# A change to a kernel

A Trainium2 kernel in Tile for eight cores. Each change is traced through the code before it is run; then its result is given, and at the end why.

## The inputs

From the reference program:

~~~python
kernel_name = 'mk_prb_d1_jaxref_r4_d07222'
~~~

The reference program's inputs, by name, type and shape, before any split over the cores:

~~~text
L0_attn_h_t: bfloat16 [8, 1024, 256]
L0_attn_W_DQ: bfloat16 [256, 32]
L0_attn_b_DQ: bfloat16 [32]
L0_attn_W_UQ: bfloat16 [32, 1024]
L0_attn_b_UQ: bfloat16 [1024]
L0_attn_W_DKV: bfloat16 [256, 32]
L0_attn_b_DKV: bfloat16 [32]
L0_attn_W_UK: bfloat16 [32, 1024]
L0_attn_b_UK: bfloat16 [1024]
L0_attn_W_UV: bfloat16 [32, 1024]
L0_attn_b_UV: bfloat16 [1024]
L0_attn_W_QR: bfloat16 [32, 256]
L0_attn_b_QR: bfloat16 [256]
L0_attn_W_KR: bfloat16 [256, 32]
L0_attn_b_KR: bfloat16 [32]
L0_attn_W_O: bfloat16 [1024, 256]
L0_attn_b_O: bfloat16 [256]
L0_ffn_g_info: bfloat16 [12, 2, 256]
L0_ffn_W_qkv: bfloat16 [256, 768]
L0_ffn_W_proj: bfloat16 [256, 256]
L0_ffn_b_proj: bfloat16 [256]
~~~

## The kernel

This version passes the check below. Parts that the changes do not touch are left out, as marked.

~~~python
import math
import concourse.bass as bass
import concourse.tile as tile
from concourse import mybir
from concourse.masks import make_identity
F32 = mybir.dt.float32
F16 = mybir.dt.float16
BF16 = mybir.dt.bfloat16
I32 = mybir.dt.int32
AF = mybir.ActivationFunctionType
ALU = mybir.AluOpType
AX = mybir.AxisListType
NT = 8
NH = 8
FH = 16
SCALE = 1.0 / math.sqrt(160.0)
EPS = 1e-5
EB = 20
SHIFT = 20.0
SLOT = 904.0
def input_shard_spec():
    return {"L0_attn_h_t": (("core_a", "core_b", "hbm"), None, None)}
def kernel(tc, ins, outs):
    nc = tc.nc
    I = lambda n: ins["L0_attn_" + n]
    J = lambda n: ins["L0_ffn_" + n]
    out = outs[0]
    import contextlib
    with contextlib.ExitStack() as st:
        cp = st.enter_context(tc.sbuf_pool(name="const", bufs=1))
        wp = st.enter_context(tc.sbuf_pool(name="work", bufs=2))
        ep = st.enter_context(tc.sbuf_pool(name="ep", bufs=1))
        ps_s = st.enter_context(tc.psum_pool(name="ps_s", bufs=2))
        ps_m = st.enter_context(tc.psum_pool(name="ps_m", bufs=2))
        ps_a = st.enter_context(tc.psum_pool(name="ps_a", bufs=2))
        PE, ACT, DVE = mybir.EngineType.PE, mybir.EngineType.Activation, mybir.EngineType.DVE
        first = contextlib.ExitStack()
        first.enter_context(tc.manual_schedule(engines={PE, ACT}))
        def psm(shape, dt=F32):
            return ps_m.tile(shape, dt, tag="mx", name="mx")
        def psa(shape, dt=F32):
            return ps_a.tile(shape, dt, tag="acc", name="acc")
        x_sb = cp.tile([128, NT, 256], BF16, name="x_sb")
        xv = I("h_t")[0].rearrange("(p n) d -> p n d", n=NT)
        nc.sync.dma_start(out=x_sb[:, 0:2, :], in_=xv[:, 0:2, :])
        nc.scalar.dma_start(out=x_sb[:, 2:4, :], in_=xv[:, 2:4, :])
        nc.sync.dma_start(out=x_sb[:, 4:6, :], in_=xv[:, 4:6, :])
        nc.scalar.dma_start(out=x_sb[:, 6:8, :], in_=xv[:, 6:8, :])
        eps_t = cp.tile([128, 1], F32, name="eps_t")
        nc.vector.memset(eps_t[:], EPS)
        warm = cp.tile([128, 1], F32, name="warm")
        nc.scalar.activation(out=warm[:], in_=eps_t[:], func=AF.Sqrt)
        wt0 = ep.tile([128, 2, 1024], BF16, tag="E", bufs=EB, name="wt0")
        wt1 = ep.tile([128, 2, 1024], BF16, tag="E", bufs=EB, name="wt1")
        wuq, wuk, wuv, wqr = wt0[0:33, 0, :], wt0[0:32, 1, :], wt1[0:33, 0, :], wt1[0:33, 1, 0:256]
        nc.scalar.dma_start(out=wuq[0:32, :], in_=I("W_UQ")[:, :])
        nc.scalar.dma_start(out=wuq[32:33, :], in_=I("b_UQ").rearrange("(o d) -> o d", o=1))
        nc.scalar.dma_start(out=wuk[:, :], in_=I("W_UK")[:, :])
        nc.scalar.dma_start(out=wuv[0:32, :], in_=I("W_UV")[:, :])
        nc.scalar.dma_start(out=wuv[32:33, :], in_=I("b_UV").rearrange("(o d) -> o d", o=1))
        nc.scalar.dma_start(out=wqr[0:32, :], in_=I("W_QR")[:, :])
        nc.scalar.dma_start(out=wqr[32:33, :], in_=I("b_QR").rearrange("(o d) -> o d", o=1))
        wqkv = cp.tile([128, 2, 768], BF16, name="wqkv")
        nc.sync.dma_start(out=wqkv[:], in_=J("W_qkv").rearrange("(k p) d -> p k d", p=128))
        wcat = cp.tile([128, 2, 160], BF16, name="wcat")
        for i, n in enumerate(("W_DKV", "W_KR", "W_DKV", "W_KR", "W_DQ")):
            nc.sync.dma_start(out=wcat[:, :, 32 * i:32 * i + 32], in_=I(n).rearrange("(k p) d -> p k d", p=128))
        qg = cp.tile([128, 256], BF16, name="qg")
        nc.sync.dma_start(out=qg[:], in_=J("g_info")[0, 0:1, :].broadcast_to([128, 256]))
        bkv = cp.tile([128, 1], BF16, name="bkv")
        for i, n in enumerate(("b_DKV", "b_KR", "b_DKV", "b_KR")):
            nc.sync.dma_start(out=bkv[32 * i:32 * i + 32, :], in_=I(n).rearrange("(d o) -> d o", o=1))
        bdq = cp.tile([32, 1], BF16, name="bdq")
        nc.sync.dma_start(out=bdq[:], in_=I("b_DQ").rearrange("(d o) -> d o", o=1))
        bkvr = cp.tile([1, 32], BF16, name="bkvr")
        nc.sync.dma_start(out=bkvr[:], in_=I("b_DKV").rearrange("(o d) -> o d", o=1))
        wo = ep.tile([128, NH, 256], BF16, tag="E", bufs=EB, name="wo")
        nc.sync.dma_start(out=wo[:], in_=I("W_O").rearrange("(h p) d -> p h d", p=128))
        wpj = cp.tile([128, 2, 256], BF16, name="wpj")
        nc.sync.dma_start(out=wpj[:], in_=J("W_proj").rearrange("(k p) d -> p k d", p=128))
        brow = cp.tile([1, 2, 256], BF16, name="brow")
        nc.sync.dma_start(out=brow[:, 0, :], in_=I("b_O").rearrange("(o d) -> o d", o=1))
        nc.sync.dma_start(out=brow[:, 1, :], in_=J("b_proj").rearrange("(o d) -> o d", o=1))
        id16 = cp.tile([128, 128], F16, name="id16")
        make_identity(nc, id16[:])
        wqp = cp.tile([128, 2, 2, FH, 32], BF16, name="wqp")
        nc.gpsimd.memset(wqp[:].bitcast(F32), 0.0)
        idb = cp.tile([128, 128], BF16, name="idb")
        make_identity(nc, idb[:])
        id32 = cp.tile([128, 128], F32, name="id32")
        make_identity(nc, id32[:])
        ones = cp.tile([1, 128], F16, name="ones")
        nc.vector.memset(ones[:], 1.0)
        oneb = cp.tile([1, 128], BF16, name="oneb")
        nc.vector.memset(oneb[:], 1.0)
        mEO = cp.tile([128, 2], F32, name="mEO")
# ... lines 97 to 99 left out
        mv = cp.tile([128, NT, 2], F32, name="mv")
        std = cp.tile([128, NT], F32, name="std")
        rstd = cp.tile([128, NT], F32, name="rstd")
        nmr = cp.tile([128, NT], F32, name="nmr")
        xn = ep.tile([128, NT, 256], F16, tag="E", bufs=EB, name="xn")
        xnT = cp.tile([128, 2, 1024], F16, name="xnT")
        for n in range(NT):
            stt = wp.tile([128, 6], F32, tag="bn", bufs=4, name="bn")
            nc.vector.bn_stats(out=stt[:], in_=x_sb[:, n, :])
            nc.vector.bn_aggr(out=mv[:, n, :], in_=stt[:])
        c1 = cp.tile([128, 1], F32, name="c1")
# ... lines 111 to 113 left out
        cEO = cp.tile([128, 2], F32, name="cEO")
# ... lines 115 to 119 left out
        for n in (0, 1, 2, 3, 4, 5, 6, 7):
            eng = nc.vector if n in (0, 1, 2, 6) else nc.gpsimd
            eng.tensor_scalar(out=xn[:, n, :], in0=x_sb[:, n, :], scalar1=rstd[:, n:n + 1],
                              scalar2=nmr[:, n:n + 1], op0=ALU.mult, op1=ALU.add)
        def wq_pad(g, qk):
            nc.gpsimd.tensor_copy(
                out=wqp[:, qk, :, 4 * g:4 * g + 4, 0:16],
                in_=wqkv[:, :, qk * 256 + 64 * g:qk * 256 + 64 * g + 64].rearrange("p k (h d) -> p k h d", d=16))
        wq_pad(0, 1)
        wq_pad(0, 0)
        uqT = cp.tile([128, NH, 34], BF16, name="uqT")
        ukT = cp.tile([128, NH, 34], BF16, name="ukT")
        uvT = cp.tile([128, NH, 34], BF16, name="uvT")
        aw = cp.tile([33, NH, 64], F16, name="aw")
        nw = cp.tile([128, 2, 256], F16, name="nw")
        biasb = cp.tile([128, 256], F16, name="biasb")
        def f_wT(src, dst, r):
            p = psa([128, NH, 34], BF16)
            for h in range(NH):
                nc.tensor.transpose(out=p[:, h, 0:r], in_=src[0:r, h * 128:(h + 1) * 128], identity=idb[0:r, 0:r])
            nc.scalar.copy(out=dst[:, :, 0:r], in_=p[:, :, 0:r])
        def f_aw():
            p = psm([33, NH, 32])
            for h in range(NH):
                nc.tensor.matmul(out=p[:, h, :], lhsT=uqT[:, h, 0:33], rhs=ukT[:, h, 0:32], start=True, stop=True)
            nc.vector.tensor_scalar(out=aw[:, :, 0:32], in0=p[:], scalar1=SCALE, scalar2=None, op0=ALU.mult)
            nc.gpsimd.tensor_scalar(out=aw[:, :, 32:64], in0=wqr[0:33, 0:256].rearrange("p (h d) -> p h d", d=32),
                                    scalar1=SCALE, scalar2=0.0, op0=ALU.mult, op1=ALU.add)
        def f_nw(c):
            p = psm([128, 256])
            for j in range(4):
                h = 4 * c + j
                nc.tensor.matmul(out=p[32 * j:32 * j + 32, :], lhsT=uvT[:, h, 0:32], rhs=wo[:, h, :],
                                 start=True, stop=True)
            nc.vector.tensor_copy(out=nw[:, c, :], in_=p[:])
        def f_biasb():
            p = psm([128, 256])
            for h in range(NH):
                nc.tensor.matmul(out=p[:], lhsT=uvT[:, h, 32:33].broadcast_to([128, 128]), rhs=wo[:, h, :], start=(h == 0),
                                 stop=False)
            for i in range(2):
                nc.tensor.matmul(out=p[:], lhsT=oneb[:], rhs=brow[:, i, :], start=False, stop=(i == 1))
            nc.vector.tensor_copy(out=biasb[:], in_=p[:])
        def tr_quarter(u):
            pt = psm([128, 2, 256], F16)
            for j in range(2):
                for k in range(2):
                    nc.tensor.transpose(out=pt[:, k, j * 128:(j + 1) * 128],
                                        in_=xn[:, 2 * u + j, k * 128:(k + 1) * 128], identity=id16[:])
            nc.vector.tensor_copy(out=xnT[:, :, u * 256:(u + 1) * 256], in_=pt[:])
        qT = cp.tile([128, 4, 1024], F16, name="qT")
        kE = cp.tile([128, 4, 1024], F16, name="kE")
        kO = cp.tile([128, 4, 1024], F16, name="kO")
        def ffn_qk(g, qk, lo, w, act=False, dst=None, pool=psm, pm=False):
            sl = slice(lo, lo + w)
            q_, e_, o_ = dst or (qT[:, g, :], kE[:, g, :], kO[:, g, :])
            p = pool([128, 512])
            for k in range(2):
                nc.tensor.matmul(out=p[:, 0:w], lhsT=wqp[:, qk, k, 4 * g:4 * g + 4, :], rhs=xnT[:, k, sl],
                                 start=(k == 0), stop=(k == 1))
            if qk == 0:
                nc.vector.tensor_scalar(out=q_[:, sl], in0=p[:, 0:w], scalar1=c1[:], scalar2=None, op0=ALU.add)
            else:
                if pm:
                    kt = wp.tile([128, 256], F16, tag="kt", name="kt")
                    nc.vector.tensor_copy(out=kt[:], in_=p[:, 0:w])
                    for i, o in enumerate((e_, o_)):
                        nc.gpsimd.tensor_scalar(out=o[:, sl], in0=kt[:], scalar1=mEO[:, i:i + 1],
                                                scalar2=cEO[:, i:i + 1], op0=ALU.mult, op1=ALU.add)
                    return
                nc.vector.tensor_scalar(out=e_[:, sl], in0=p[:, 0:w], scalar1=mEO[:, 0:1], scalar2=cEO[:, 0:1],
                                        op0=ALU.mult, op1=ALU.add)
                if act:
                    nc.scalar.activation(out=o_[:, sl], in_=p[:, 0:w], func=AF.Identity, scale=mEO[:, 1:2],
                                         bias=cEO[:, 1:2])
                else:
                    nc.vector.tensor_scalar(out=o_[:, sl], in0=p[:, 0:w], scalar1=mEO[:, 1:2], scalar2=cEO[:, 1:2],
                                            op0=ALU.mult, op1=ALU.add)
        stage = {}
        def f_up(qk, u):
            if not stage:
                stage[0] = ep.tile([128, 2, 1024], F16, tag="E", bufs=EB, name="stage")
            p = psm([128, 256])
            for k in range(2):
                nc.tensor.matmul(out=p[:], lhsT=wqkv[:, k, qk * 256 + 128:qk * 256 + 256], rhs=xnT[:, k, u * 256:u * 256 + 256],
                                 start=(k == 0), stop=(k == 1))
            nc.vector.tensor_copy(out=stage[0][:, qk, u * 256:u * 256 + 256], in_=p[:])
        def f_fill():
            for t, a in ((kE, cEO[:, 0:1]), (kO, cEO[:, 1:2]), (qT, c1[:])):
                for g in (2, 3):
                    nc.gpsimd.tensor_scalar(out=t[:, g, :], in0=xnT[:, 0, :], scalar1=0.0, scalar2=a, op0=ALU.mult, op1=ALU.add)
        def f_sc(qk):
            for h in range(8):
                t = qT if qk == 0 else kO if h % 2 else kE
                j = 32 * (h % 4)
                nc.sync.dma_start(out=t[j:j + 16, 2 + h // 4, :], in_=stage[0][16 * h:16 * h + 16, qk, :])
        def quarter(u):
            tr_quarter(u)
            f_wT(wuq, uqT, 33)
            f_wT(wuk, ukT, 32)
            ffn_qk(0, 1, 256 * u, 256, act=(u == 0))
            ffn_qk(0, 0, 256 * u, 256)
            f_wT(wuv, uvT, 33)
        def ffn_block(chunks):
            return [("f", g, c, kp, eo) for g in range(4) for c in chunks for kp in range(4) for eo in range(2)]
        def mla_block(q0, nq):
            nk = 512 // nq
            return [("m", q0, nq, hp, k0, nk) for hp in range(4) for k0 in range(0, NT, nk)]
        seq = (ffn_block((0, 1)) + ffn_block((2,)) + mla_block(0, 256) + ffn_block((3,))[:16] + mla_block(256, 256) +
               ffn_block((3,))[16:] + mla_block(512, 256) + mla_block(768, 128) + mla_block(896, 128))
        E = {}
        S = {}
        def s_half(m):
            if m % 2 == 0:
                E[m // 2] = ep.tile([128, 2, 1024], BF16, tag="E", bufs=EB, name="E")
            et = E[m // 2]
            chain = seq[m][0] == "m" and seq[m][2] == 256 and seq[m][4] >= 4
            if not chain:
                S[m % 2] = ps_s.tile([128, 1024], F32, tag="s", name="s")
            sc = S[m % 2]
            if seq[m][0] == "f":
                _, g, c, kp, eo = seq[m]
                kk = kE if eo == 0 else kO
                v = sc[:].rearrange("p (j b q) -> p j b q", j=2, b=2)
                for b in range(2):
                    kb = 2 * kp + b
                    for j in range(2):
                        nc.tensor.matmul(out=v[:, j, b, :], lhsT=kk[64 * j:64 * j + 64, g, kb * 128:(kb + 1) * 128],
                                         rhs=qT[64 * j:64 * j + 64, g, c * 256:(c + 1) * 256], start=True, stop=True)
                nc.scalar.activation(out=et[:, m % 2, :], in_=sc[:], func=AF.Exp, scale=0.25)
            else:
                _, q0, nq, hp, k0, nk = seq[m]
                v = sc[:].rearrange("p (j b q) -> p j b q", j=2, b=nk)
                kk, ko = (kd, 512) if chain else (k2, 0)
                if not chain:
# ... lines 255 to 259 left out
                for i in range(nk):
                    ks = slice((k0 + i) * 128 - ko, (k0 + i + 1) * 128 - ko)
                    for j in range(2):
                        rs = slice(64 * j, 64 * j + 64)
                        nc.tensor.matmul(out=v[:, j, i, :], lhsT=kk[rs, ks], rhs=q2[rs, hp, q0:q0 + nq],
                                         start=False, stop=True, skip_group_check=True)
                nc.scalar.activation(out=et[:, m % 2, :], in_=sc[:], func=AF.Exp)
        accs = {}
        zall = cp.tile([128, 16, 4, 2, 2], F32, name="zall")
        def av_ffn(m):
# ... lines 270 to 289 left out
            if last:
                fa = wp.tile([128, 272], F32, tag="fa", name="fa")
                nc.vector.tensor_copy(out=fa[:], in_=accs["a"][0][:, 0:272])
                ft = wp.tile([128, 272], F32, tag="fs", name="fs")
                nc.vector.tensor_tensor(out=ft[:], in0=accs["a"][1][:, 0:272], in1=fa[:], op=ALU.add)
                fs = ft[:].rearrange("p (h q s d) -> p h q s d", h=4, q=2, s=2)
                z = zall[:, 4 * g + c, :, :, :]
                nc.gpsimd.tensor_copy(out=z, in_=fs[:, :, :, :, 16])
                zc = wp.tile([128, 4, 2, 2], F32, tag="zc", name="zc")
                nc.vector.tensor_scalar(out=zc[:], in0=fs[:, :, :, :, 16], scalar1=1e-30, scalar2=None, op0=ALU.max)
                zr = wp.tile([128, 4, 2, 2], F32, tag="zr", name="zr")
                nc.vector.reciprocal(out=zr[:], in_=zc[:])
                nc.gpsimd.tensor_tensor(out=zr[:], in0=zr[:],
                                        in1=selq[:, None, 2 * c:2 * c + 2, :].broadcast_to([128, 4, 2, 2]), op=ALU.mult)
                o1 = wp.tile([128, 4, 2, 2, 16], F32, tag="o1", name="o1")
                nc.gpsimd.tensor_tensor(out=o1[:], in0=fs[:, :, :, :, 0:16],
                                        in1=zr[:, :, :, :, None].broadcast_to([128, 4, 2, 2, 16]), op=ALU.mult)
                nc.gpsimd.tensor_tensor(
                    out=of[:, 2 * c:2 * c + 2, 64 * g:64 * g + 64].rearrange("p q (h d) -> p h q d", d=16),
                    in0=o1[:, :, :, 0, :], in1=o1[:, :, :, 1, :], op=ALU.add)
            return last
        uns = {}
        def av_mla(m):
# ... lines 313 to 317 left out
            if hp == 0 and k0 == 0:
                uns[q0] = wp.tile([128, 2, 256], F16, tag="un", bufs=5, name="un")
# ... lines 320 to 336 left out
            fa = wp.tile([128, 272], F32, tag="fa", name="fa")
            nc.vector.tensor_copy(out=fa[:, 0:w], in_=accs["a"][0][:, 0:w])
            ft = wp.tile([128, 272], F32, tag="fs", name="fs")
            nc.vector.tensor_tensor(out=ft[:, 0:w], in0=accs["a"][1][:, 0:w], in1=fa[:, 0:w], op=ALU.add)
            fs = ft[:, 0:w].rearrange("p (h q d) -> p h q d", h=4, q=nb)
            zr = wp.tile([128, 4, nb], F32, tag="zr2", name="zr2")
            nc.vector.reciprocal(out=zr[:], in_=fs[:, :, :, 32])
            eng = nc.vector if m == 191 else nc.gpsimd
            eng.tensor_tensor(
                out=uns[q0][:, 0:nb, 128 * hq:128 * hq + 128].rearrange("p q (h d) -> p h q d", d=32),
                in0=fs[:, :, :, 0:32], in1=zr[:, :, :, None].broadcast_to([128, 4, nb, 32]), op=ALU.mult)
            return q0, nb, hq
        def rsqrt(x, shape, tag, eng):
            y = cp.tile(shape, F32, name=tag + "y")
            t = cp.tile(shape, F32, name=tag + "t")
            nc.vector.tensor_scalar(out=y[:].bitcast(I32), in0=x[:].bitcast(I32), scalar1=1, scalar2=None,
                                    op0=ALU.logical_shift_right)
            nc.vector.tensor_scalar(out=y[:].bitcast(I32), in0=y[:].bitcast(I32), scalar1=-1, scalar2=0x5F3759DF,
                                    op0=ALU.mult, op1=ALU.add)
            for _ in range(3):
                eng.tensor_tensor(out=t[:], in0=y[:], in1=y[:], op=ALU.mult)
                eng.tensor_tensor(out=t[:], in0=t[:], in1=x[:], op=ALU.mult)
                eng.tensor_scalar(out=t[:], in0=t[:], scalar1=-0.5, scalar2=1.5, op0=ALU.mult, op1=ALU.add)
                eng.tensor_tensor(out=y[:], in0=y[:], in1=t[:], op=ALU.mult)
            return y
        wg = cp.tile([128, 2, 48], F16, name="wg")
        ss = cp.tile([128, NT, FH], F32, name="ss")
        vraw = cp.tile([128, NT, 256], F16, name="vraw")
        bkvr16 = cp.tile([1, 48], F16, name="bkvr16")
        sims = cp.tile([128, 3, NT], F32, name="sims")
        vm = cp.tile([128, NT, 34], F16, name="vm")
        mall = cp.tile([128, 8, 2], F32, name="mall")
        selk = cp.tile([128, NT, 2], F32, name="selk")
        selq = cp.tile([128, NT, 2], F32, name="selq")
        unsel = cp.tile([128, NT, 2], F32, name="unsel")
        va = cp.tile([128, NT, FH, 2, 17], BF16, name="va")
        of = cp.tile([128, NT, 256], F16, name="of")
        pdt = {}
        sqs = {}
        def f_wg():
            qgf = wp.tile([128, 256], F32, tag="qgf", bufs=1, name="qgf")
            nc.gpsimd.tensor_tensor(out=qgf[:], in0=qg[:], in1=qg[:], op=ALU.mult)
            qss = wp.tile([128, FH], F32, tag="qss", bufs=1, name="qss")
            nc.vector.tensor_reduce(out=qss[:], in_=qgf[:].rearrange("p (h d) -> p h d", d=16), axis=AX.X, op=ALU.add)
            qsr = rsqrt(qss, [128, FH], "qg", nc.vector)
            for k in range(2):
                tmp = wp.tile([128, 256], F32, tag="wgt", name="wgt")
                nc.gpsimd.tensor_tensor(out=tmp[:], in0=wqkv[:, k, 0:256], in1=qg[:], op=ALU.mult)
                tmr = wp.tile([128, FH], F32, tag="wgr", name="wgr")
                nc.vector.tensor_reduce(out=tmr[:], in_=tmp[:].rearrange("p (h d) -> p h d", d=16), axis=AX.X, op=ALU.add)
                nc.vector.tensor_tensor(out=wg[:, k, 0:16], in0=tmr[:], in1=qsr[:], op=ALU.mult)
                nc.gpsimd.tensor_copy(out=wg[:, k, 16:48], in_=wcat[:, k, 0:32])
            nc.vector.memset(bkvr16[:], 0.0)
            nc.vector.tensor_copy(out=bkvr16[:, 16:48], in_=bkvr[:])
        def f_sim(n):
            if n == 0:
                pdt[0] = psa([128, NT, 48])
            pd = pdt[0]
            p = psm([128, 256])
            for k in range(2):
                nc.tensor.matmul(out=p[:], lhsT=xnT[:, k, n * 128:(n + 1) * 128], rhs=wqkv[:, k, 0:256],
                                 start=(k == 0), stop=(k == 1))
            for k in range(2):
                nc.tensor.matmul(out=pd[:, n, :], lhsT=xnT[:, k, n * 128:(n + 1) * 128], rhs=wg[:, k, :],
                                 start=(n == 0 and k == 0), stop=False, skip_group_check=True)
            nc.tensor.matmul(out=pd[:, n, :], lhsT=ones[:, :], rhs=bkvr16[:, :],
                             start=False, stop=(n == NT - 1), skip_group_check=True)
            qv = wp.tile([128, 256], F16, tag="qv", name="qv")
            nc.vector.tensor_copy(out=qv[:], in_=p[:])
            sqs[n] = wp.tile([128, 256], F32, tag="sq", bufs=3, name="sq")
            nc.gpsimd.tensor_tensor(out=sqs[n][:], in0=qv[:], in1=qv[:], op=ALU.mult)
        def f_simr(n):
            nc.vector.tensor_reduce(out=ss[:, n, :], in_=sqs[n][:].rearrange("p (h d) -> p h d", d=16), axis=AX.X,
                                    op=ALU.add)
        def f_v(n):
            p = psm([128, 256])
            for k in range(2):
                nc.tensor.matmul(out=p[:], lhsT=xnT[:, k, n * 128:(n + 1) * 128], rhs=wqkv[:, k, 512:768],
                                 start=(k == 0), stop=(k == 1))
            nc.vector.tensor_copy(out=vraw[:, n, :], in_=p[:])
        rns = []
        def f_simq():
            rns.append(rsqrt(ss, [128, NT, FH], "rn", nc.gpsimd))
        def f_simx():
            pd = pdt[0]
            cs = cp.tile([128, NT, FH], F32, name="cs")
            nc.vector.tensor_tensor(out=cs[:], in0=pd[:, :, 0:16], in1=rns[0][:], op=ALU.mult)
            nc.vector.tensor_reduce(out=sims[:, 2, :], in_=cs[:], axis=AX.X, op=ALU.add)
            nc.vector.tensor_copy(out=sims[:, 0, :], in_=sims[:, 2, :])
            nc.vector.tensor_scalar(out=sims[:, 1, :], in0=sims[:, 2, :], scalar1=-1.0, scalar2=None, op0=ALU.mult)
            nc.vector.memset(sims[0:1, 0:2, 0:5], -1e30)
            mm = cp.tile([128, 2], F32, name="mm")
# ... lines 429 to 434 left out
        mg = cp.tile([128, 2], F32, name="mg")
        m22 = cp.tile([2, 2], F32, name="m22")
        ones32 = cp.tile([2, 128], F32, name="ones32")
        mp = {}
        def f_mask0():
            nc.vector.tensor_reduce(out=mg[:], in_=mall[:].rearrange("p r f -> p f r"), axis=AX.X, op=ALU.max)
        def f_mask1():
            pt = psm([2, 128])
            nc.tensor.transpose(out=pt[:], in_=mg[:], identity=id32[:])
            m2 = cp.tile([2, 1], F32, name="m2")
            nc.vector.tensor_reduce(out=m2[:], in_=pt[:], axis=AX.X, op=ALU.max)
            nc.vector.tensor_scalar(out=m22[:], in0=id32[0:2, 0:2], scalar1=m2[:], scalar2=None, op0=ALU.mult)
        def f_mask2():
            pt = psm([128, 2])
            nc.tensor.matmul(out=pt[:], lhsT=ones32[:], rhs=m22[:], start=True, stop=True)
            ma = cp.tile([128, 2], F32, name="ma")
            nc.vector.tensor_copy(out=ma[:], in_=pt[:])
            thr = cp.tile([128, 1], F32, name="thr")
# ... lines 453 to 460 left out
            for n in range(NT):
                nc.gpsimd.tensor_copy(out=va[:, n, :, :, 16], in_=selk[:, n, None, :].broadcast_to([128, FH, 2]))
                for s in range(2):
                    eng = nc.vector if (s == 0 and (n < 2 or n % 2 == 0)) or (s == 1 and n < 1) else nc.gpsimd
                    eng.tensor_scalar(out=va[:, n, :, s, 0:16],
                                      in0=vraw[:, n, :].rearrange("p (h d) -> p h d", d=16),
                                      scalar1=selk[:, n, s:s + 1], scalar2=0.0, op0=ALU.mult, op1=ALU.add)
            nc.vector.tensor_scalar(out=unsel[:], in0=selq[:], scalar1=0.25, scalar2=None, op0=ALU.is_lt)
        k2 = cp.tile([128, 1024], F16, name="k2")
        kd = cp.tile([128, 512], F16, name="kd")
        oneK = cp.tile([128, 128], F16, name="oneK")
        mq = cp.tile([128, 4, 512], F16, name="mq")
        cq = cp.tile([33, 1024], F16, name="cq")
        q2 = cp.tile([128, 4, 1024], F16, name="q2")
        def f_memsets():
            nc.gpsimd.memset(ones32[:], 1.0)
            nc.gpsimd.memset(cq[32:33, :], 1.0)
            nc.gpsimd.memset(oneK[:].bitcast(F32), 0.0)
            for j in range(2):
                nc.gpsimd.memset(oneK[64 * j:64 * j + 1, :], 1.0)
            for i in range(4):
                nc.gpsimd.memset(mq[:, i, :].bitcast(F32), 0.0)
            nc.gpsimd.memset(vm[:, :, 32:34], 1.0)
        def f_k(u):
            sl = slice(u * 256, (u + 1) * 256)
            p = psm([128, 256])
            for k in range(2):
                nc.tensor.matmul(out=p[:], lhsT=wcat[:, k, 0:128], rhs=xnT[:, k, sl], start=(k == 0), stop=(k == 1))
            nc.vector.tensor_scalar(out=k2[:, sl], in0=p[:], scalar1=bkv[:], scalar2=None, op0=ALU.add)
            if u >= 2:
                so = slice((u - 2) * 256, (u - 1) * 256)
                nc.vector.scalar_tensor_tensor(out=kd[:, so], in0=p[:], scalar=bkv[:], in1=k2[:, so], op0=ALU.add,
                                               op1=ALU.subtract)
        def f_c(u):
            sl = slice(u * 256, (u + 1) * 256)
            p = psm([32, 256])
            for k in range(2):
                nc.tensor.matmul(out=p[:], lhsT=wcat[:, k, 128:160], rhs=xnT[:, k, sl], start=(k == 0), stop=(k == 1))
            nc.vector.tensor_scalar(out=cq[0:32, sl], in0=p[:], scalar1=bdq[:], scalar2=None, op0=ALU.add)
        def f_q(hp, c):
            sl = slice(c * 256, (c + 1) * 256)
            p = psm([128, 256])
            nc.tensor.matmul(out=p[:], lhsT=aw[:, 2 * hp:2 * hp + 2, :], rhs=cq[:, sl], start=True, stop=True)
            nc.vector.tensor_copy(out=q2[:, hp, sl], in_=p[:])
        nmT = cp.tile([NH, 512], F16, name="nmT")
        nmq = {}
        def f_max(qb, hp, t):
            if qb not in nmq:
                nmq[qb] = wp.tile([128, NH, 2], F32, tag="nm2", name="nm2")
            nm2 = nmq[qb]
            qs, ts = slice(qb * 128, qb * 128 + 128), slice(t * 512, (t + 1) * 512)
            ps = {}
            for j in range(2):
                ps[j] = psm([128, 512])
                rs = slice(64 * j, 64 * j + 64)
                nc.tensor.matmul(out=ps[j][:], lhsT=q2[rs, hp, qs], rhs=k2[rs, ts], start=True, stop=True)
            for j in range(2):
                nc.vector.tensor_reduce(out=nm2[:, 2 * hp + j, t:t + 1], in_=ps[j][:], axis=AX.X, op=ALU.max, negate=True)
        nms = {}
        def f_nm(qb):
            nms[qb] = wp.tile([128, NH], F16, tag="nm", name="nm")
            with nc.allow_low_precision(reason="softmax shift rounded to fp16"):
                nc.vector.tensor_reduce(out=nms[qb][:], in_=nmq[qb][:], axis=AX.X, op=ALU.min)
        def f_maxT(qb):
            pt = psm([NH, 128], F16)
            nc.tensor.transpose(out=pt[:], in_=nms[qb][:], identity=id16[:])
            nc.vector.tensor_copy(out=nmT[:, qb % 4 * 128:qb % 4 * 128 + 128], in_=pt[:])
        def f_maxD(c):
            dl = slice(c % 2 * 256, c % 2 * 256 + 256)
            for hp in range(4):
                for j in range(2):
                    nc.sync.dma_start(out=mq[64 * j:64 * j + 1, hp, dl], in_=nmT[2 * hp + j:2 * hp + j + 1, dl])
        flag = cp.tile([1, 1], I32, name="flag")
        gd = {}
        def f_guard1():
            g1 = ep.tile([128, 4, 256], F32, tag="E", bufs=EB, name="g1")
# ... lines 537 to 546 left out
            ok = cp.tile([128, 1], F32, name="ok")
            nc.vector.tensor_reduce(out=ok[:], in_=a, axis=AX.X, op=ALU.min)
            gd["ok"] = ok
        def f_guard2():
            pt = psm([1, 128])
            nc.tensor.transpose(out=pt[:], in_=gd["ok"][:], identity=id32[:])
            mn = cp.tile([1, 1], F32, name="mn")
            nc.vector.tensor_reduce(out=mn[:], in_=pt[:], axis=AX.X, op=ALU.min)
            nc.vector.tensor_scalar(out=flag[:], in0=mn[:], scalar1=0.5, scalar2=None, op0=ALU.is_lt)
        def f_guard3():
            bad = nc.values_load(flag[0:1, 0:1], engines=(mybir.EngineType.PE, mybir.EngineType.Activation,
                                                          mybir.EngineType.DVE))
            with tc.If(bad > 0, preferred_fallthrough_block=False):
                pA, pB = psm([128, 512]), psm([128, 512])
                mb = ep.tile([128, 2, 1024], BF16, tag="E", bufs=EB, name="mb")
                sm = ep.tile([128, 1024], F32, tag="E", bufs=EB, name="fsm")
                ee = ep.tile([128, 2, 1024], F16, tag="E", bufs=EB, name="fe")
                w = wp.tile([128, 128], F32, tag="fbw", bufs=1, name="fbw")
                sc = wp.tile([128, 4], F32, tag="fsc", bufs=1, name="fsc")
                o0 = wp.tile([128, 16], F32, tag="fo0", bufs=1, name="fo0")
# ... lines 567 to 572 left out
                for g in range(4):
                    for j in range(4):
# ... lines 575 to 577 left out
                        for n in range(NT):
                            for s in range(2):
                                for t, p in enumerate((pA, pB)):
# ... lines 581 to 583 left out
                                    nc.vector.tensor_tensor(out=sm[:, ts], in0=p[:], in1=mb[:, s, ts], op=ALU.add)
                                nc.vector.tensor_reduce(out=sc[:, 0:1], in_=sm[:], axis=AX.X, op=ALU.max)
                                nc.vector.tensor_scalar(out=sc[:, 1:2], in0=sc[:, 0:1], scalar1=-0.25, scalar2=None,
                                                        op0=ALU.mult)
                                nc.scalar.activation(out=ee[:, 0, :], in_=sm[:], func=AF.Exp, scale=0.25,
                                                     bias=sc[:, 1:2], accum_out=sc[:, 2:3])
                                pt = pA[:].bitcast(F16)
                                for k in range(NT):
# ... lines 592 to 594 left out
                                for k in range(NT):
                                    nc.tensor.matmul(out=pB[:, 0:16], lhsT=ee[:, 1, k * 128:(k + 1) * 128],
                                                     rhs=vraw[:, k, 16 * h:16 * h + 16], start=(k == 0), stop=(k == NT - 1))
                                nc.vector.reciprocal(out=sc[:, 3:4], in_=sc[:, 2:3])
                                nc.vector.tensor_tensor(out=sc[:, 3:4], in0=sc[:, 3:4], in1=selq[:, n, s:s + 1], op=ALU.mult)
                                if s == 0:
                                    nc.vector.tensor_scalar(out=o0[:], in0=pB[:, 0:16], scalar1=sc[:, 3:4], scalar2=None,
                                                            op0=ALU.mult)
                                else:
                                    nc.vector.scalar_tensor_tensor(out=of[:, n, 16 * h:16 * h + 16], in0=pB[:, 0:16],
                                                                   scalar=sc[:, 3:4], in1=o0[:], op0=ALU.mult, op1=ALU.add)
        parts = {}
        ots = {}
        uts = {}
        def f_ofT(n):
            pt = psm([128, 2, 128], F16)
            for k in range(2):
                nc.tensor.transpose(out=pt[:, k, :], in_=of[:, n, k * 128:(k + 1) * 128], identity=id16[:])
            ots[n] = wp.tile([128, 2, 128], F16, tag="ot", bufs=3, name="ot")
            nc.vector.tensor_copy(out=ots[n][:], in_=pt[:])
        def f_unT(q0, qb, k):
            pt = psm([128, 128], F16)
            nc.tensor.transpose(out=pt[:], in_=uns[q0][:, qb, k * 128:(k + 1) * 128], identity=id16[:])
            uts[q0 // 128 + qb, k] = wp.tile([128, 128], F16, tag="ut", bufs=6, name="ut")
            nc.vector.tensor_copy(out=uts[q0 // 128 + qb, k][:], in_=pt[:])
        def mm_ffn(p, n):
            for k in range(2):
                nc.tensor.matmul(out=p[:], lhsT=ots[n][:, k, :], rhs=wpj[:, k, :], start=(k == 0),
                                 stop=(k == 1))
        def mm_mla(p, n):
            for k in range(2):
                nc.tensor.matmul(out=p[:], lhsT=uts[n, k][:], rhs=nw[:, k, :], start=(k == 0),
                                 stop=(k == 1))
        def f_xb(i):
            parts[i] = ep.tile([128, 4, 256], F32, tag="E", bufs=EB, name="part")
            nc.gpsimd.tensor_tensor(out=parts[i][:], in0=x_sb[:, 4 * i:4 * i + 4, :],
                                    in1=biasb[:, None, :].broadcast_to([128, 4, 256]), op=ALU.add)
        def f_part(n):
            p = psm([128, 256])
            (mm_mla if n < 4 else mm_ffn)(p, n)
            nc.vector.tensor_tensor(out=parts[n // 4][:, n % 4, :], in0=p[:], in1=parts[n // 4][:, n % 4, :], op=ALU.add)
        def f_out(n):
            p = psm([128, 256])
            (mm_ffn if n < 4 else mm_mla)(p, n)
            res = wp.tile([128, 256], BF16, tag="res", bufs=3, name="res")
            nc.vector.tensor_tensor(out=res[:], in0=p[:], in1=parts[n // 4][:, n % 4, :], op=ALU.add)
            rv = ep.tile([128, 8, 256], BF16, tag="E", bufs=EB, name="rv")
            with tc.collective(replica_groups=[list(range(8))], shared_outs=[rv[:]], sems=1) as cc:
                (recv,) = cc.sems
                cc.remote_dma_broadcast_einops(rv[:], res[:], remote_sem=recv, repeat="R p f -> S p R f")
                cc.wait_inc(recv, 16, acquire=[rv[:]])
            nc.sync.dma_start(out=out.rearrange("r (p n) d -> p r n d", n=NT)[:, :, n, :], in_=rv[:])
        class Job:
            def __init__(self, slot, dl, pe, banks, dve, f, mode=128, tol=120, key=None, after=(), gap=1):
                self.slot, self.dl, self.pe, self.banks, self.dve, self.f, self.mode, self.tol = (
                    slot, dl, pe, banks, dve, f, mode, tol)
                self.key, self.after, self.gap = key, after, gap
            def ready(self, m):
                return self.slot <= m and all(k in done and done[k] + self.gap <= m for k in self.after)
        jobs = []
        done = {}
        def add(*a, **k):
            jobs.append(Job(*a, **k))
        M = dict(pe=0.0, dve=0.0, mode=64, exp=[-904.0, -904.0], bank=[0.0, 0.0], acc=0.0, av=0, patience=0)
        def switch(mode):
            if M["mode"] != mode:
                M["pe"] += 109
                M["mode"] = mode
        def dve_ops(t, costs):
            for c in costs:
                M["dve"] = max(M["dve"], t + 100) + c
            return M["dve"]
        def fits(j, limit):
            t = M["pe"]
            if j.banks:
                t = max(t, sorted(M["bank"])[j.banks - 1] + 60)
                if t - M["pe"] > M["patience"]:
                    return False
            sw = 0 if M["mode"] == j.mode or not j.pe else 109 * (2 if j.mode == 128 else 1)
            return t + sw + j.pe <= limit + j.tol
        def run(j):
            if j.pe:
                switch(j.mode)
            if j.banks:
                M["pe"] = max(M["pe"], sorted(M["bank"])[j.banks - 1] + 60)
            M["pe"] += j.pe
            j.f()
            done[j.key] = M["m"]
            end = dve_ops(M["pe"], j.dve)
            if j.banks:
                bk = sorted(M["bank"])
                for i in range(j.banks):
                    bk[i] = end if j.banks == 1 else end - 600 * (j.banks - 1 - i)
                M["bank"] = bk
        QM = 64
        first_slot = {0: 96, 1: 128, 2: 160, 3: 176}
        for u in range(1, 4):
            add(2 * u - 2, 2 * u, 260, 1, [330], lambda u=u: tr_quarter(u))
            add(2 * u - 2, 2 * u, 280, 1, [330, 330], lambda u=u: ffn_qk(0, 1, 256 * u, 256))
        add(2, 7, 280, 1, [330], lambda: ffn_qk(0, 0, 256, 256))
        for n in range(NT):
            add(3 + n, 20, 380, 1, [330], lambda n=n: f_sim(n), tol=250, key=("sim", n))
            add(5 + n, 99, 0, 0, [335], lambda n=n: f_simr(n), key=("simr", n), after=[("sim", n)], gap=2)
        add(0, 99, 0, 0, [160, 160], f_simq, key="simq", after=[("simr", n) for n in range(NT)], gap=0)
        add(0, 99, 0, 0, [200, 200, 70, 70, 70, 100, 330], f_simx, key="simx", after=["simq"], gap=7)
        add(4, 99, 0, 0, [], lambda: [wq_pad(1, qk) for qk in (1, 0)])
        add(8, 99, 0, 0, [], f_fill, key="fill")
        add(12, 99, 0, 0, [], f_memsets)
        for u in range(4):
            add(7 + u, 16 + 2 * u - 1, 280, 1, [330], lambda u=u: ffn_qk(1, 1, 256 * u, 256, pm=True))
        add(8, 15, 280, 1, [330], lambda: ffn_qk(1, 0, 0, 256))
        add(12, 23, 280, 1, [330], lambda: ffn_qk(1, 0, 256, 256))
        for qk in (1, 0):
            for u in range(4):
                add(8, 24, 280, 1, [330], lambda qk=qk, u=u: f_up(qk, u), key=("up", qk, u))
            add(8, 28, 0, 0, [], lambda qk=qk: f_sc(qk), key=("sc", qk), after=[("up", qk, u) for u in range(4)] + ["fill"])
        for n in range(NT):
            add(12 + n, 99, 280, 1, [330], lambda n=n: f_v(n), tol=200, key=("v", n))
        MK = 16
        add(MK, 99, 0, 0, [85], f_mask0, key="m0", after=["simx"], gap=6)
        add(MK + 1, 99, 60, 1, [200, 130], f_mask1, key="m1", after=["m0"])
        add(MK + 2, 99, 60, 1, [70, 130, 200, 80, 80, 18, 18, 196, 196, 196, 196, 196, 80], f_mask2, key="m2", after=["m1"] + [("v", n) for n in range(NT)])
        add(16, 30, 150, 1, [330], f_aw, key="aw")
        add(17, 36, 300, 1, [330], lambda: f_nw(0), tol=200, key="nw0")
        add(18, 36, 300, 1, [330], lambda: f_nw(1), tol=200, key="nw1")
        add(24, 40, 1310, 1, [330], f_biasb, tol=700, key="biasb")
        for u in range(4):
            add(16 + u, 40, 280, 1, [330, 330], lambda u=u: f_k(u), key=("k", u))
        for u in range(4):
            add((18, 40, 62, 80)[u], (40, 60, 82, 100)[u], 280, 1, [330], lambda u=u: f_c(u), key=("c", u))
        fq0 = {0: 22, 1: 50, 2: 72, 3: 90}
        for c in range(4):
            for hp in range(4):
                add(fq0[c] + hp, fq0[c] + 20, 150, 1, [330], lambda hp=hp, c=c: f_q(hp, c), key=("q", hp, c),
                    mode=QM, after=["aw", ("c", c)])
        for g in range(2):
            add(46 + 3 * g, 62 + 8 * g, 280, 1, [330], lambda g=g: ffn_qk(g, 0, 512, 256))
            add(80 + g, (111, 119)[g], 280, 1, [330], lambda g=g: ffn_qk(g, 0, 768, 256))
        add(99, 0, 0, 0, [], lambda: f_xb(0), key="xb0", after=["biasb"])
        add(140, 0, 0, 0, [], lambda: f_xb(1), key="xb1")
        maxes = [(qb, hp, t) for qb in range(NT) for hp in range(4) for t in range(2)]
        def first_av(a):
            return seq[a][3] == 0 and seq[a][4] == 0 if seq[a][0] == "f" else seq[a][3] % 2 == 0 and seq[a][4] == 0
        def s_cost(m):
            return 262 if m > 191 or seq[m][0] == "f" or seq[m][2] == 256 and seq[m][4] >= 4 else 524
        def run_av(m):
# ... lines 741 to 743 left out
            if seq[a][0] == "f":
# ... lines 745 to 749 left out
                if last:
                    M["acc"] = dve_ops(M["pe"], [348, 348])
                    dve_ops(0, [80, 169])
                    if g == 3 and c == 3:
                        add(m + 2, 0, 0, 0, [270] * 4 + [200] * 3 + [335], f_guard1, key="g1")
                        add(m + 5, 0, 60, 1, [198, 69], f_guard2, key="g2", after=["g1"], gap=3)
                        add(m + 7, 0, 0, 0, [], f_guard3, key="g3", after=["g2"], gap=2)
                        for n in range(NT):
                            add(m + 8 + n, 0, 90, 1, [198], lambda n=n: f_ofT(n), key=("oT", n), after=["g3"])
                            add(m + 9 + n, 0, 270, 1, [335],
                                (lambda n=n: f_out(n)) if n < 4 else (lambda n=n: f_part(n)),
                                key=("end" if n < 4 else "part", n),
                                after=[("oT", n), "xb1"] + ([("part", n)] if n < 4 else []))
                return last
            if first_av(a):
# ... lines 765 to 767 left out
            if fin:
                M["acc"] = dve_ops(M["pe"], [348, 348])
                dve_ops(0, [80] if a < 191 else [80, 335])
                q0, nb, hq = fin
                for qb in range(nb):
                    n = q0 // 128 + qb
                    add(m + 1, 0, 50, 1, [140], lambda q0=q0, qb=qb, hq=hq: f_unT(q0, qb, hq), key=("uT", n, hq))
                    if hq == 1:
                        add(m + 2, 0, 270, 1, [335],
                            (lambda n=n: f_part(n)) if n < 4 else (lambda n=n: f_out(n)),
                            key=("part" if n < 4 else "end", n),
                            after=[("uT", n, 0), ("uT", n, 1), "xb0"]
                            + ([] if n < 4 else [("part", n)]))
            return fin is not None
        def filler():
            if M["av"] < 192 and not first_av(M["av"]) and "a" in accs:
                for r in range(2):
                    nc.tensor.matmul(out=accs["a"][r][:, 272:400], lhsT=kE[64 * r:64 * r + 64, 0, 0:128],
                                     rhs=qT[64 * r:64 * r + 64, 0, 0:128], start=False, stop=False, skip_group_check=True)
                M["pe"] += 66
        quarter(0)
        f_wg()
        first.close()
        st.enter_context(tc.manual_schedule(engines={PE, ACT, DVE}))
        for m in range(192):
            M["m"] = m
            while "m2" in done and m - M["av"] > 2 * (EB - 2 - (m >= 96) - (m >= 136) - 3 * (m > 160)):
                run_av(m)
            while True:
                late = [j for j in jobs if j.dl and j.dl <= m]
                if not late:
                    break
                j = next(j for j in late if all(k in done for k in j.after))
                jobs.remove(j)
                run(j)
            switch(64)
            M["pe"] = max(M["pe"], M["exp"][-2] + 60) + s_cost(m)
            if seq[m][0] == "m":
                assert ("mD", seq[m][1] // 256) in done
                assert all(("q", hp, seq[m][1] // 256) in done for hp in range(4))
            s_half(m)
            M["exp"].append(max(M["exp"][-1], M["pe"] + 70) + SLOT)
            ncost = s_cost(m + 1)
            limit = max(M["exp"][-1], M["exp"][-2] + 60 + ncost) - ncost - 80
            eff = 0
            def try_job(js, tol, hot=False):
                wait = [j for j in js if j.pe and j.banks == 1]
                batch = hot or M["mode"] == 128
                if not batch and len(wait) > 1:
                    t = max(M["pe"], max(M["bank"]) + 60)
                    batch = t + 218 + wait[0].pe + wait[1].pe <= limit + tol + 100
                for j in js:
                    if j.pe == 0 or batch and fits(j, limit + tol):
                        jobs.remove(j)
                        run(j)
                        return 600 if j.pe else 1
                return 0
# ... lines 825 to 837 left out
            def try_max(ahead):
# ... lines 839 to 857 left out
                if hp == 3 and t == 1:
                    add(m + 1, first_slot[c] - 5, 0, 0, [85], lambda qb=qb: f_nm(qb), key=("nm", qb))
                    add(m + 2, first_slot[c] - 4, 60, 1, [67], lambda qb=qb: f_maxT(qb), key=("mT", qb),
                        after=[("nm", qb)])
                    if qb % 2 == 1:
                        add({2: 113, 3: 145}.get(c, 0), first_slot[c] - 3, 0, 0, [], lambda c=c: f_maxD(c),
                            key=("mD", c), after=[("mT", qb - 1), ("mT", qb)])
                return 512
            def aim(m):
                pts = ((0, 0), (30, 0), (88, 24), (120, 38), (152, 55), (168, 64), (999, 64))
                for (a, u), (e, v) in zip(pts, pts[1:]):
                    if a <= m < e:
                        return u + (v - u) * (m - a) / (e - a)
# ... lines 871 to 901 left out
~~~

## The check

Each version is built for the chip and then run in the instruction-level simulator with its race detector on. The run must end, and the outputs must be finite and agree with the reference within bounds. A version can fail by a data race, a semaphore race, a deadlock, NaN or inf, wrong values, a read of memory that it has not written, or a refusal by the build. The simulator fills memory that was never written with NaN and refuses most reads of bytes that still belong to an earlier tile. Tile gives a tile its slot at its first write; tiles of one tag take their slots in the order in which the code first writes them, while other ready work may be reordered; a deadlock over slots is found when the kernel is built.

## Change 1, to the kernel above

~~~diff
--- before.py
+++ after.py
@@ -46,6 +46,8 @@
         nc.scalar.dma_start(out=x_sb[:, 2:4, :], in_=xv[:, 2:4, :])
         nc.sync.dma_start(out=x_sb[:, 4:6, :], in_=xv[:, 4:6, :])
         nc.scalar.dma_start(out=x_sb[:, 6:8, :], in_=xv[:, 6:8, :])
+        wqkv = cp.tile([128, 2, 768], BF16, name="wqkv")
+        nc.sync.dma_start(out=wqkv[:], in_=J("W_qkv").rearrange("(k p) d -> p k d", p=128))
         eps_t = cp.tile([128, 1], F32, name="eps_t")
         nc.vector.memset(eps_t[:], EPS)
         warm = cp.tile([128, 1], F32, name="warm")
@@ -53,15 +55,13 @@
         wt0 = ep.tile([128, 2, 1024], BF16, tag="E", bufs=EB, name="wt0")
         wt1 = ep.tile([128, 2, 1024], BF16, tag="E", bufs=EB, name="wt1")
         wuq, wuk, wuv, wqr = wt0[0:33, 0, :], wt0[0:32, 1, :], wt1[0:33, 0, :], wt1[0:33, 1, 0:256]
-        nc.scalar.dma_start(out=wuq[0:32, :], in_=I("W_UQ")[:, :])
-        nc.scalar.dma_start(out=wuq[32:33, :], in_=I("b_UQ").rearrange("(o d) -> o d", o=1))
-        nc.scalar.dma_start(out=wuk[:, :], in_=I("W_UK")[:, :])
-        nc.scalar.dma_start(out=wuv[0:32, :], in_=I("W_UV")[:, :])
-        nc.scalar.dma_start(out=wuv[32:33, :], in_=I("b_UV").rearrange("(o d) -> o d", o=1))
-        nc.scalar.dma_start(out=wqr[0:32, :], in_=I("W_QR")[:, :])
-        nc.scalar.dma_start(out=wqr[32:33, :], in_=I("b_QR").rearrange("(o d) -> o d", o=1))
-        wqkv = cp.tile([128, 2, 768], BF16, name="wqkv")
-        nc.sync.dma_start(out=wqkv[:], in_=J("W_qkv").rearrange("(k p) d -> p k d", p=128))
+        nc.sync.dma_start(out=wuq[0:32, :], in_=I("W_UQ")[:, :])
+        nc.sync.dma_start(out=wuq[32:33, :], in_=I("b_UQ").rearrange("(o d) -> o d", o=1))
+        nc.sync.dma_start(out=wuk[:, :], in_=I("W_UK")[:, :])
+        nc.sync.dma_start(out=wuv[0:32, :], in_=I("W_UV")[:, :])
+        nc.sync.dma_start(out=wuv[32:33, :], in_=I("b_UV").rearrange("(o d) -> o d", o=1))
+        nc.sync.dma_start(out=wqr[0:32, :], in_=I("W_QR")[:, :])
+        nc.sync.dma_start(out=wqr[32:33, :], in_=I("b_QR").rearrange("(o d) -> o d", o=1))
         wcat = cp.tile([128, 2, 160], BF16, name="wcat")
         for i, n in enumerate(("W_DKV", "W_KR", "W_DKV", "W_KR", "W_DQ")):
             nc.sync.dma_start(out=wcat[:, :, 32 * i:32 * i + 32], in_=I(n).rearrange("(k p) d -> p k d", p=128))
@@ -207,7 +207,7 @@
         def f_fill():
             for t, a in ((kE, cEO[:, 0:1]), (kO, cEO[:, 1:2]), (qT, c1[:])):
                 for g in (2, 3):
-                    nc.gpsimd.tensor_scalar(out=t[:, g, :], in0=xnT[:, 0, :], scalar1=0.0, scalar2=a, op0=ALU.mult, op1=ALU.add)
+                    nc.gpsimd.tensor_scalar(out=t[:, g, :], in0=wqp[:, 0].rearrange("p k h d -> p (k h d)"), scalar1=0.0, scalar2=a, op0=ALU.mult, op1=ALU.add)
         def f_sc(qk):
             for h in range(8):
                 t = qT if qk == 0 else kO if h % 2 else kE
@@ -378,7 +378,7 @@
             nc.gpsimd.tensor_tensor(out=qgf[:], in0=qg[:], in1=qg[:], op=ALU.mult)
             qss = wp.tile([128, FH], F32, tag="qss", bufs=1, name="qss")
             nc.vector.tensor_reduce(out=qss[:], in_=qgf[:].rearrange("p (h d) -> p h d", d=16), axis=AX.X, op=ALU.add)
-            qsr = rsqrt(qss, [128, FH], "qg", nc.vector)
+            qsr = rsqrt(qss, [128, FH], "qg", nc.gpsimd)
             for k in range(2):
                 tmp = wp.tile([128, 256], F32, tag="wgt", name="wgt")
                 nc.gpsimd.tensor_tensor(out=tmp[:], in0=wqkv[:, k, 0:256], in1=qg[:], op=ALU.mult)
@@ -401,9 +401,9 @@
                                  start=(n == 0 and k == 0), stop=False, skip_group_check=True)
             nc.tensor.matmul(out=pd[:, n, :], lhsT=ones[:, :], rhs=bkvr16[:, :],
                              start=False, stop=(n == NT - 1), skip_group_check=True)
-            qv = wp.tile([128, 256], F16, tag="qv", name="qv")
+            qv = wp.tile([128, 256], F16, tag="qv", bufs=3, name="qv")
             nc.vector.tensor_copy(out=qv[:], in_=p[:])
-            sqs[n] = wp.tile([128, 256], F32, tag="sq", bufs=3, name="sq")
+            sqs[n] = wp.tile([128, 256], F32, tag="sq", bufs=6, name="sq")
             nc.gpsimd.tensor_tensor(out=sqs[n][:], in0=qv[:], in1=qv[:], op=ALU.mult)
         def f_simr(n):
             nc.vector.tensor_reduce(out=ss[:, n, :], in_=sqs[n][:].rearrange("p (h d) -> p h d", d=16), axis=AX.X,
@@ -693,12 +693,12 @@
             add(2 * u - 2, 2 * u, 280, 1, [330, 330], lambda u=u: ffn_qk(0, 1, 256 * u, 256))
         add(2, 7, 280, 1, [330], lambda: ffn_qk(0, 0, 256, 256))
         for n in range(NT):
-            add(3 + n, 20, 380, 1, [330], lambda n=n: f_sim(n), tol=250, key=("sim", n))
-            add(5 + n, 99, 0, 0, [335], lambda n=n: f_simr(n), key=("simr", n), after=[("sim", n)], gap=2)
+            add(4 + n, 20, 380, 1, [330], lambda n=n: f_sim(n), tol=250, key=("sim", n), after=["wg"], gap=3)
+            add(5 + n, 99, 0, 0, [335], lambda n=n: f_simr(n), key=("simr", n), after=[("sim", n)], gap=3)
         add(0, 99, 0, 0, [160, 160], f_simq, key="simq", after=[("simr", n) for n in range(NT)], gap=0)
         add(0, 99, 0, 0, [200, 200, 70, 70, 70, 100, 330], f_simx, key="simx", after=["simq"], gap=7)
         add(4, 99, 0, 0, [], lambda: [wq_pad(1, qk) for qk in (1, 0)])
-        add(8, 99, 0, 0, [], f_fill, key="fill")
+        add(1, 3, 0, 0, [335, 160, 160, 335, 335, 80, 80], f_wg, key="wg")
         add(12, 99, 0, 0, [], f_memsets)
         for u in range(4):
             add(7 + u, 16 + 2 * u - 1, 280, 1, [330], lambda u=u: ffn_qk(1, 1, 256 * u, 256, pm=True))
@@ -707,7 +707,7 @@
         for qk in (1, 0):
             for u in range(4):
                 add(8, 24, 280, 1, [330], lambda qk=qk, u=u: f_up(qk, u), key=("up", qk, u))
-            add(8, 28, 0, 0, [], lambda qk=qk: f_sc(qk), key=("sc", qk), after=[("up", qk, u) for u in range(4)] + ["fill"])
+            add(8, 28, 0, 0, [], lambda qk=qk: f_sc(qk), key=("sc", qk), after=[("up", qk, u) for u in range(4)])
         for n in range(NT):
             add(12 + n, 99, 280, 1, [330], lambda n=n: f_v(n), tol=200, key=("v", n))
         MK = 16
@@ -786,7 +786,7 @@
                                      rhs=qT[64 * r:64 * r + 64, 0, 0:128], start=False, stop=False, skip_group_check=True)
                 M["pe"] += 66
         quarter(0)
-        f_wg()
+        f_fill()
         first.close()
         st.enter_context(tc.manual_schedule(engines={PE, ACT, DVE}))
         for m in range(192):
~~~

### Trace

**1. Diff, hunk by hunk.**
- (a) `wqkv` tile and its sync load move up, ahead of `eps_t`.
- (b) The seven loads into `wt0`/`wt1` (tag "E") move from `nc.scalar` to `nc.sync`.
- (c) `f_fill` takes `in0` from `wqp[:, 0]` instead of `xnT[:, 0, :]`; it writes `kE`, `kO`, `qT`, groups 2 and 3.
- (d) The `rsqrt` in `f_wg` iterates on GpSimd; it touches `qgy`, `qgt`.
- (e) Tag "qv" goes from 2 to 3 slots, tag "sq" from 3 to 6.
- (f) Jobs: `sim` slot becomes 4+n, after "wg", gap 3; `simr` gap becomes 3; the "fill" job is replaced by "wg".
- (g) `f_sc` drops "fill" from its `after` list.
- (h) `f_wg()` after `quarter(0)` becomes `f_fill()`.

**2. Hunk (a).** `wqkv` is a const tile under its own name, loaded once. Its readers (`wq_pad`, `f_wg`, `f_sim`, `f_v`, `f_up`) all stand later in the code, and Tile orders each behind the load. Nothing reads the name before its new line.

**3. Hunk (b).** Can changing queues disturb a slot or an order? The first writes of tag "E" stay `wt0`, `wt1`, `wo`, `xn`. The bytes written match: `wt0[0:33,0,:]`, `wt0[0:32,1,:]`, `wt1[0:33,0,:]`, `wt1[0:33,1,0:256]`. The Trainium skill's DMA page says DMAs through one engine are not ordered in completion. No order among the loads is needed: the loads cover disjoint bytes, and the readers `f_wT` and `f_aw` carry Tile's dependencies on each one. They are plain copies without a cast, which SP may issue. ACT, manually scheduled here, simply has fewer instructions ahead of its `scalar.copy`.

**4. Hunk (c), shape.** `wqp` is [128, 2, 2, 16, 32]. `wqp[:, 0]` is [128, 2, 16, 32], and merging `(k h d)` gives 2·16·32 = 1024 contiguous bf16 values. The output `t[:, g, :]` is [128, 1024] F16. Partitions are 0–127 on both sides, SBUF only, so GpSimd may run it. The scalars are [128, 1] F32, as before.

**5. Hunk (c), contents.** Is every byte of `wqp[:, 0]` written and finite? `nc.gpsimd.memset(wqp[:].bitcast(F32), 0.0)` covers the whole tile, including columns 16:32 of each head and heads not yet padded. `wq_pad(0, 0)` then writes finite weights in heads 0–3. Multiplying by 0.0 and adding `a` therefore gives `a`, the same fill as with `xnT`. The difference matters because at the new call place only quarter 0 of `xnT` exists; reading `wqp` removes that problem. `cEO` and `c1` are already used by `ffn_qk(0, 1, ...)` and `ffn_qk(0, 0, ...)` inside `quarter(0)`, though lines 111–119 that write them are left out.

**6. Later write of `wqp`.** The job `[wq_pad(1, qk) for qk in (1, 0)]` has slot 4 and writes heads 4–7 after `f_fill` read them. This is a write after a read that Tile records from the access history; both run on GpSimd, where the skill's GPSIMD page denies a barrier between cores, but each core touches its own 16 partitions in both instructions.

**7. Hunk (g).** Could `f_sc` now land before the fill? `f_fill()` is traced before the 192-step loop, and the `f_sc` DMAs are traced from slot 8. They overlap on `t[j:j + 16, 2 + h // 4, :]`, so the DMA waits for the fill as a write-after-write. No remaining printed job names "fill"; the two printed uses are both gone. `ffn_qk` writes only groups 0 and 1, so nothing else is overwritten by the earlier fill.

**8. Hunk (f), availability of wg.** `add(1, 3, 0, 0, ..., f_wg, key="wg")` has `dl` 3 and no `after`. At m = 3 the printed late loop runs it if it has not run already, and `run` sets `done["wg"]`. So every `f_sim` that requires "wg" comes later in program order than the writes of `wg` and `bkvr16`. At m = 20 the late loop checks `all(k in done ...)`, which then holds, so `next(...)` finds a job. `f_sim(0)` creates `pdt[0]`, and it stays first in both list order and slot order.

**9. f_wg under manual DVE order.** Can DVE and GpSimd wait on each other? DVE order is: reduce to `qss` (needs GpSimd `qgf`), two shifts on `y`, reduce to `tmr` (needs `tmp`), multiply into `wg[:, 0, 0:16]` (needs GpSimd `y`), then k = 1. GpSimd order is `qgf`, twelve iteration ops (need the DVE shifts), `tmp`, copy. Each wait points to an earlier line. The "wgt" and "wgr" tags see two tiles in two slots; "qgf" and "qss" one each. The first write of `y` is on DVE and of `t` on GpSimd, both before their reads. These operands are F32 in SBUF.

**10. Hunk (e), slots when sims bunch.** Run all eight at m = 20, before any `simr`. DVE copy `qv(n)` needs the GpSimd square `n-3`; the last, `qv(7)`, needs square 4, and `sq` 0–5 fit in six slots. So no DVE copy waits for a `simr` later in DVE order. Squares 6 and 7 wait for `simr(0)` and `simr(1)`, which depend only on squares 0 and 1. In the ordinary case, one per trip, about four squares are live.

**11. Space.** Growth is 512 + 3·1024 = 3584 bytes per partition. Tag "E" takes 20·4096 = 81920; the printed const and work tiles come to roughly 105 KiB together, leaving a margin well above 5 KiB of about 208 KiB. Left-out lines may hold more tiles, so this total is approximate.

**12. Does the later chain starve tag "E"?** With wg at m = 1: sim(7) at 11, simr at 14, simq 14, simx 21, m0 27, m1 28, m2 29. Before: 10, 12, 12, 19, 25, 26, 27. At m = 29 fifteen E tiles exist, fewer than 20 with `wo` added. AV forced runs begin when `m - M["av"] > 36`. If jobs slip by several trips, E[18] at m = 36 is still only the nineteenth; `biasb` frees `wo` from slot 24 on. The exact job picks sit in `try_job`'s callers and try_av, try_max, which are left out, so the slack is not provable to the last trip.

**13. Weighing.** No ordering, shape or initial-value fault was found. The riskiest new access is the early `f_fill` read of `wqp[:, 0]`; the full memset of `wqp` closes it. The residual risk is a scheduling slip in the unseen job picks. The forecast is that this version will pass.

Verdict before the run: it passes the check (chance of passing: 86 in 100).

### Result

The version passed the check.

## Why change 1 passed

A near version deadlocked:

~~~text
concourse.bass_interp.DeadlockException: Deadlock detected!
Tile sq_582 (needed by I-583, InstTensorTensor from kernel.py::407) is waiting for a slot of tag 'sq' (without tag= or offset=, a tile's tag is its name) of pool 'work' (bufs=3); all of that tag's slots are held by sq_529, sq_539, sq_549.
Tile qv_600 (needed by I-601, InstTensorCopy from kernel.py::405) is waiting for a slot of tag 'qv' (without tag= or offset=, a tile's tag is its name) of pool 'work' (bufs=2); all of that tag's slots are held by qv_580, qv_590.
[cut]
~~~

From that version to this one:

~~~diff
--- before.py
+++ after.py
@@ -402,7 +402,7 @@
             nc.tensor.matmul(out=pd[:, n, :], lhsT=ones[:, :], rhs=bkvr16[:, :],
                              start=False, stop=(n == NT - 1), skip_group_check=True)
-            qv = wp.tile([128, 256], F16, tag="qv", name="qv")
+            qv = wp.tile([128, 256], F16, tag="qv", bufs=3, name="qv")
             nc.vector.tensor_copy(out=qv[:], in_=p[:])
-            sqs[n] = wp.tile([128, 256], F32, tag="sq", bufs=3, name="sq")
+            sqs[n] = wp.tile([128, 256], F32, tag="sq", bufs=6, name="sq")
             nc.gpsimd.tensor_tensor(out=sqs[n][:], in0=qv[:], in1=qv[:], op=ALU.mult)
         def f_simr(n):
~~~

The tightest place is the slot count of "qv" and "sq". `first.close()` is followed by `manual_schedule(engines={PE, ACT, DVE})`, so DVE keeps the order traced. Each `f_sim` has DVE copy into `qv` and GpSimd square it into `sqs[n]`; only `f_simr`, a later DVE reduction, frees the `sq` slot.

With "qv" at 2 and "sq" at 3 the near version closed a ring. The message shows the copy into `qv_600` waiting for a slot held by `qv_580` and `qv_590`; the square needing `sq_582` waiting on `sq_529`, `sq_539`, `sq_549`. Likely `qv_580` feeds `sq_582`, and the reductions that would free the three stand behind the `qv_600` copy on DVE. The message is cut, so that last link is not printed.

The lines `tag="qv", bufs=3` and `tag="sq", bufs=6` break it. Copy n needs square n−3 done; the last copy, n = 7, needs square 4, and squares 0 to 5 have slots without any reduction. So no copy waits for a reduction, even if all eight `f_sim` are traced first. Squares 6 and 7 then wait only for reductions of finished squares. The deciding rule, slots held until their readers finish against a fixed DVE order, comes from the code and the message. The build found the ring, so no program reached a chip.

The trace in hindsight. The forecast was right. Step 10 decided it: its count (copy 7 needs square 4, six "sq" slots) is exact. Its "about four squares are live" is false for this job order: the near message likely shows six sims in flight, three held squares, one waiting for `sq_582`, and copies `qv_590` and `qv_600`. Step 11's "roughly 105 KiB together" is low; the printed const and work tiles add up to about 117 KiB, which with 80 KiB of "E" still fits. Step 9's "two shifts on `y`" is wrong in a detail: the second DVE operation is a multiply and an add; the order it argues from stands. Step 13's "riskiest new access is the early `f_fill` read" looked in the wrong place: that read did no harm, and the near failure was the slot ring. Step 12 rested on left-out callers; the pass settles that doubt about tag "E", and step 11's about left-out tiles.

To carry over. When a change moves or delays the jobs that free a tag's slots on an engine with a manual order, count how many producers can be traced before the first release, and check that each copy on that engine can get its slot without a release that stands behind it.
